# A change to a kernel

A Trainium2 kernel in raw Bass. Each change is traced through the code before it is run; then its result is given, and at the end why.

## The inputs

From the reference program:

~~~python
kernel_name = 'mk_adj_preln_d1_adj_512_c4a3c4'
_drawn_inputs = setup_inputs
def setup_inputs(seed: int = 0):
    np.random.seed(seed)
    _w = jnp.asarray
    def _rec_inputs():
        import jax
        import jax.numpy as jnp
        _gk = jax.random.key(seed)
        x = -0.0005963 + 1.001 * jax.random.normal(jax.random.fold_in(_gk, 1), (6144, 512), jnp.float32)
        _a = jax.random.bernoulli(jax.random.fold_in(_gk, 2), 0.00520833, (6144, 6144))
        _a = jnp.logical_or(_a, jnp.swapaxes(_a, -1, -2))
        _a = jnp.logical_or(_a, jnp.eye(6144, dtype=bool))
        adj = _a.astype(jnp.int32)
        return x, adj
    x, adj = _rec_inputs()
    def _L0_gnn_setup():
        import jax, jax.numpy as jnp
        import numpy as np
        N = 6144
        IN_FEATS = 512
        OUT_FEATS = 64
        NHEADS = 8
        ALPHA = 0.2
        NEG_BIG = -9000000000000000.0
        key = jax.random.key(seed)
        k_x, k_adj, k_w, k_a1, k_a2 = jax.random.split(key, 5)
        x = jax.random.normal(k_x, (N, IN_FEATS), dtype=jnp.float32)
        adj = jax.random.randint(k_adj, (N, N), 0, 2, dtype=jnp.int32)
        gain = 1.414
        bw = gain * np.sqrt(6.0 / (IN_FEATS + OUT_FEATS))
        W = jax.random.uniform(k_w, (NHEADS, IN_FEATS, OUT_FEATS), jnp.float32, -bw, bw)
        ba = gain * np.sqrt(6.0 / (OUT_FEATS + 1))
        a1 = jax.random.uniform(k_a1, (NHEADS, OUT_FEATS), jnp.float32, -ba, ba)
        a2 = jax.random.uniform(k_a2, (NHEADS, OUT_FEATS), jnp.float32, -ba, ba)
        return {'x': x, 'adj': adj, 'W': W, 'a1': a1, 'a2': a2}
    _L0_gnn_all = _L0_gnn_setup()
    _L0_gnn_in = {k: v for k, v in _L0_gnn_all.items() if k in ('W', 'a1', 'a2', )}
    del _L0_gnn_all
    return {
        "x": x,
        "adj": adj,
        "L0_gnn_W": _L0_gnn_in["W"],
        "L0_gnn_a1": _L0_gnn_in["a1"],
        "L0_gnn_a2": _L0_gnn_in["a2"],
    }
def setup_inputs(seed=0):
    import zlib
    import numpy as np
    out = dict(_drawn_inputs(seed))
    spreads = {}
    factors = {}
    for name, (base, spread) in spreads.items():
        noise = np.random.default_rng([zlib.crc32(name.encode()), seed]).standard_normal(out[name].shape)
        drawn = base * np.exp(spread * noise) if base else spread * noise
        out[name] = jnp.asarray(drawn.astype(out[name].dtype))
    for name, factor in factors.items():
        out[name] = (out[name] * factor).astype(out[name].dtype)
    return out
~~~

## The kernel

This version passes the check below. Parts that the changes do not touch are left out, as marked.

~~~python
import concourse.bass as bass
from concourse import mybir
from contextlib import ExitStack
def gat_kernel(nc, x, adj, w, a1, a2, out):
    dt = mybir.dt
    f32, f16, bf16, f8, i32, i16, u8, i8 = (dt.float32, dt.float16, dt.bfloat16, dt.float8e5, dt.int32,
                                           dt.int16, dt.uint8, dt.int8)
    ALU = mybir.AluOpType
    ACT = mybir.ActivationFunctionType
    AX = mybir.AxisListType
    N, D = x.shape
    H, _, F = w.shape
    P = 128
    KC = D // P
    HF = H * F
    FE = F + 1
    NU = N // (2 * P)
    NT = 2 * NU
    BT = 8
    NB = NT // BT
    BN = BT * P
    NS = NB * H
    UG = 8
    G = NU // UG
    RING = 4
    PART = 2 * 2 * 2 * FE
    CH = 4
    AC = CH * 2 * P
    NAC = N // AC
# ... lines 30 to 36 stand in the diff
    x_tiles = x.rearrange("(u j e) d -> u j e d", j=P, e=2)
    adj_tiles = adj.rearrange("(u j e) m -> u e j m", j=P, e=2)
    xb_tiles = x.rearrange("(b u j e) d -> b j u e d", u=BT // 2, j=P, e=2)
    out_tiles = out.rearrange("(b u j e) d -> b j u e d", u=BT // 2, j=P, e=2)
    with ExitStack() as ctx:
        def sb(name, shape, dtype):
            return ctx.enter_context(nc.sbuf_tensor(name, shape, dtype))
        def sem(name):
            return ctx.enter_context(nc.semaphore(name))
        def carve(region, at, shape, dtype, size):
            n = size
            for s in shape:
                n *= s
            piece = region[:, at:at + n].bitcast(dtype)
            if len(shape) > 1:
                names = "abcdef"[:len(shape)]
                piece = piece.rearrange(f"p ({' '.join(names)}) -> p {' '.join(names)}",
                                        **dict(zip(names, shape)))
            return piece, at + n
        AT_BYTES = 2 * NU * BN * 2
        arena = sb("arena", [P, AT_BYTES // 2 + NT * H * FE * 4], u8)
        adj_t, ring_at = carve(arena, 0, (2 * NU, BN), i16, 2)
        adj_t32, _ = carve(arena, 0, (2 * NU, BN // 2), i32, 4)
        hx, _ = carve(arena, AT_BYTES // 2, (NT, H, FE), f32, 4)
        parts, ring_at = carve(arena, ring_at, (2, CH, 2, 2, 2 * FE), f16, 2)
        s1b, ring_at = carve(arena, ring_at, (2, BN), f32, 4)
        cmp8, _ = carve(arena, ring_at, (RING, BN, 2), u8, 1)
        cmps, _ = carve(arena, ring_at, (RING, BN, 2), i8, 1)
        cmp32, ring_at = carve(arena, ring_at, (RING, BN // 2), i32, 4)
        b8, _ = carve(arena, ring_at, (RING, BN, 2), f8, 1)
        b32, ring_at = carve(arena, ring_at, (RING, BN // 2), i32, 4)
        c8, _ = carve(arena, ring_at, (RING, BN, 2), f8, 1)
        c32, ring_at = carve(arena, ring_at, (RING, BN // 2), i32, 4)
        sums, ring_at = carve(arena, ring_at, (BT, 2, FE), f32, 4)
        assert ring_at <= AT_BYTES // 2 + NT * H * FE * 4
        adj_in = sb("adj_in", [P, 2, AC], i32)
        mask = sb("mask", [P, N], u8)
        mask_units = mask[:, :].bitcast(bf16)
        neg_s2 = sb("neg_s2", [P, NT, H], f32)
        pattern = sb("pattern", [P, NU * H * 4], u8)
        pattern8 = pattern[:, :].bitcast(f8).rearrange("p (u h r e) -> p r e u h", h=H, r=2, e=2)
        pattern32 = pattern[:, :].bitcast(i32)
        coef = sb("coef", [P, H, NT, 2], f32)
        h_sum = sb("h_sum", [P, H, FE], f32)
        em = sb("em", [P, NT, H], f32)
        fm = sb("fm", [P, NT, H], f32)
        zero_col = sb("zero_col", [P, 1], f32)
        scratch = sb("scratch", [P, SCRATCH], u8)
        at = 0
        s_all, at = carve(scratch, at, (NT, 2 * H), f32, 4)
        h_colsum, at = carve(scratch, at, (HF,), f32, 4)
        keep = at
        xin, at = carve(scratch, at, (2, 2, D), f32, 4)
        w_sq, _ = carve(scratch, at, (KC, HF), f32, 4)
        hn_t, at = carve(scratch, at, (2, KC, 2, P), f32, 4)
        w_sb, at = carve(scratch, at, (KC, HF), f32, 4)
        v_sb, at = carve(scratch, at, (KC, 2 * H), f32, 4)
        assert at <= SCRATCH
        a_b, _ = carve(scratch, keep, (2, HF), f32, 4)
        wa, _ = carve(scratch, keep + 4096, (2, HF), f32, 4)
        at = keep
        temps = []
# ... lines 99 to 105 stand in the diff
        wsum, at4 = carve(scratch, at4, (BT, FE), f32, 4)
        fill, at4 = carve(scratch, at4, (BT, FE), f32, 4)
        att, at4 = carve(scratch, at4, (BT, F), f32, 4)
        attneg, at4 = carve(scratch, at4, (BT, F), f32, 4)
        attexp, at4 = carve(scratch, at4, (BT, F), f32, 4)
        empty, at4 = carve(scratch, at4, (BT,), f32, 4)
        inverse, at4 = carve(scratch, at4, (BT,), f32, 4)
        assert at4 <= SCRATCH
        ident = sb("ident", [P, P], f32)
        ones = ident
        small = sb("small", [P, 96], f32)
        stats = small[:, 0:12].rearrange("p (e s) -> p e s", e=2)
# ... lines 118 to 124 stand in the diff
        def own(engine, kind):
            engine.sem_inc(passed[kind], 1)
        def within(value, count):
            return nc.s_assert_within(value, 0, count - 1, skip_runtime_bounds_check_because=(
                "a shift of a loop's index, whose range is fixed, rounds down"))
        def halved(tile, count):
            return within(tile >> 1, count)
        def block_of(step):
            return within(step >> (H.bit_length() - 1), NB)
        def mask_chunk(slot, chunk):
            return nc.vector.tensor_scalar(mask[:, bass.ts(chunk, AC)], adj_in[:, slot, :], 0.0, float(TOP),
                                           ALU.is_gt, ALU.mult)
        def transpose_mask(sp, pairs, columns):
            return sp.dma_start_transpose(adj_t[:, pairs, columns].bitcast(bf16), mask_units)
        with ExitStack() as c1:
# ... lines 140 to 151 left out
            hnt_psum = sem1("hnt_psum")
            hnt_dve = sem1("hnt_dve")
            hnt_act = sem1("hnt_act")
            h_psum = sem1("h_psum")
            h_copied = sem1("h_copied")
            s_psum = sem1("s_psum")
            s_copied = sem1("s_copied")
            st_psum = sem1("st_psum")
            st_copied = sem1("st_copied")
            st_stored = [sem1(f"st_stored{k}") for k in range(2)]
            colsum_done = sem1("colsum_done")
            adj1_ready = [sem1(f"adj1_ready{k}") for k in range(2)]
# ... lines 164 to 169 stand in the diff
            def _(sp):
                for c in range(KC):
                    sp.dma_start(w_sb[:, c, :].rearrange("p (h f) -> p h f", f=F),
                                 w[:, c * P:(c + 1) * P, :].rearrange("h p f -> p h f")).then_inc(loaded, 16)
                sp.dma_start(a_b[:, 0, :], a1.rearrange("h f -> (h f)").partition_broadcast(P)).then_inc(loaded, 16)
                sp.dma_start(a_b[:, 1, :], a2.rearrange("h f -> (h f)").partition_broadcast(P)).then_inc(loaded, 16)
                sp.wait_ge(wa_summed, 2 * KC)
                with sp.Fori(0, NU // PI) as i:
# ... lines 178 to 183 stand in the diff
                            sp.wait_ge(mask1_ready, 2 + NAC * (2 * i + 1))
                            own(nc.sync, "sp")
                            transpose_mask(nc.sync, slice(0, NU), bass.ds(2 * i * P, P)).then_inc(tile1_moved, 16)
                        for _, c, q in unit_chunks(i, k):
                            sp.wait_ge(mask1_ready, q + 1)
                            sp.dma_start(adj_in[:, c % 2], adj_tiles[bass.ds(i, 1), k // 3, :, c * AC:(c + 1) * AC]
                                         .rearrange("u j m -> (u j) m")).then_inc(adj1_ready[c % 2], 16)
                    sp.wait_ge(mask1_ready, 2 + NAC * (2 * i + 2))
                    own(nc.sync, "sp")
                    transpose_mask(nc.sync, slice(0, NU), bass.ds((2 * i + 1) * P, P)).then_inc(tile1_moved, 16)
                for c in range(NAC):
                    sp.wait_ge(mask1_ready, NAC * BT + c + 1)
                    sp.dma_start(adj_in[:, c % 2], adj_tiles[BT // 2, BT % 2, :, c * AC:(c + 1) * AC]).then_inc(
                        adj1_ready[c % 2], 16)
            @block.gpsimd
            def _(pool):
                nc.gpsimd.memset(ident[:], 0.0).then_inc(setup, 1)
                pool.wait_ge(setup, 1)
                nc.gpsimd.affine_select(out=ident[:], in_=ident[:], compare_op=ALU.not_equal, fill=1.0, base=0,
                                        pattern=[[-1, P]], channel_multiplier=1).then_inc(consts, 1)
                nc.gpsimd.memset(hx[:, :, :, F:FE], 1.0).then_inc(consts, 1)
                nc.gpsimd.memset(h_colsum, 0.0).then_inc(colsum_done, 1)
                colsum = h_colsum.rearrange("p (h f) -> p h f", f=F)
                with pool.Fori(0, NU // PI) as i:
                    for k in range(PI):
                        n = PI * i + k
                        for e in range(2):
                            pool.wait_ge(h_copied, 2 + 2 * n + e + 1)
                            pool.wait_ge(colsum_done, 2 * n + e + 1)
                            nc.gpsimd.tensor_tensor(colsum, colsum, hx[:, bass.ds(2 * n + e, 1), :, 0:F].rearrange(
                                "p t h f -> p (t h) f"), ALU.add).then_inc(colsum_done, 1)
            @block.vector
            def _(dve):
                nc.vector.sem_inc(mask1_ready, 2)
                nc.vector.sem_inc(hnt_dve, 1)
                nc.vector.sem_inc(s_copied, 1)
                nc.vector.sem_inc(tile1_moved, 16)
                nc.vector.memset(zero_col[:], 0.0).then_inc(consts, 1)
                dve.wait_ge(loaded, 16 * (KC + 2))
                for c in range(KC):
                    for a in range(2):
# ... lines 225 to 227 left out
                        nc.vector.tensor_tensor(wa[:, a, :], w_sb[:, c, :], a_b[:, a, :], ALU.mult).then_inc(
                            wa_ready, 1)
                        dve.wait_ge(wa_ready, m + 1)
                        nc.vector.tensor_reduce(v_sb[:, c, a * H:(a + 1) * H], wa[:, a, :].rearrange(
                            "p (h f) -> p h f", f=F), AX.X, ALU.add).then_inc(wa_summed, 1)
                def statistics(i, k):
                    n = PI * i + k
                    dve.wait_ge(x_ready[k % 2], 16 * (PI // 2 * i + k // 2 + 1))
                    for e in range(2):
                        nc.vector.bn_stats(stats[:, e, :], xin[:, k % 2, e, :]).then_inc(stat_steps, 1)
                    for e in range(2):
                        dve.wait_ge(stat_steps, 5 * n + 1 + e)
                        own(nc.vector, "dve")
                        nc.vector.bn_aggr(mv[:, e, :], stats[:, e, :]).then_inc(stat_steps, 1)
                    dve.wait_ge(stat_steps, 5 * n + 4)
                    nc.vector.tensor_scalar(sd, mv[:, :, 1], EPS, None, ALU.add).then_inc(stat_steps, 1)
                    dve.wait_ge(sd_ready, n + 1)
                    nc.vector.reciprocal(rstd, sd).then_inc(norm_ready, 1)
# ... lines 246 to 268 stand in the diff
                    mask_chunk(c % 2, c).then_inc(mask1_ready, 1)
            @block.scalar
            def _(act):
                nc.scalar.sem_inc(hnt_act, 1)
                nc.scalar.sem_inc(h_copied, 2)
                nc.scalar.sem_inc(st_copied, 1)
                for k in range(2):
                    nc.scalar.sem_inc(st_stored[k], 16)
                act.wait_ge(consts, 3)
                def normalise(i, k):
                    n = PI * i + k
                    act.wait_ge(stat_steps, 5 * n + 5)
                    nc.scalar.activation(sd, sd, ACT.Sqrt, bias=zero_col[:, 0:1]).then_inc(sd_ready, 1)
                    act.wait_ge(norm_ready, 2 * n + 2)
# ... lines 283 to 315 stand in the diff
                    n = PI * i + k
                    for e in range(2):
                        pe.wait_ge(hn_ready, 2 * n + e + 1)
                        pe.wait_ge(hnt_act if e else hnt_dve, n + 1)
                        for c in range(KC):
# ... lines 321 to 353 stand in the diff
            partial = sem2("partial")
            reduced = sem2("reduced")
            shifted = sem2("shifted")
            exps = sem2("exps")
            lengths = sem2("lengths")
            bounded = sem2("bounded")
# ... lines 360 to 362 left out
            s1_all = s_all[:, :, 0:H]
            s2_all = s_all[:, :, H:2 * H]
            e_exp, f_exp, tgt, pow2, inv2 = temps
            def over_tiles(col):
                return col[:, None, :].broadcast_to([P, NT, H])
            @block.tensor
            def _(pe):
                pe.wait_ge(partial, 3)
                for c in range(KC):
                    last = nc.tensor.matmul(bank[1][:, :], ones[:, :], w_sq[:, c, :], start=(c == 0),
                                            stop=(c == KC - 1))
                last.then_inc(sums_psum, 1)
                nc.tensor.matmul(bank[0][:, :], ones[:, :], h_colsum, start=True, stop=True).then_inc(sums_psum, 1)
            @block.gpsimd
            def _(pool):
                pool.wait_ge(partial, 1)
                nc.gpsimd.partition_all_reduce(m2, m2p, P, bass.bass_isa.ReduceOp.max).then_inc(reduced, 1)
# ... lines 380 to 395 left out
            def _(dve):
# ... lines 397 to 403 left out
                nc.vector.tensor_tensor(w_sq, w_sb, w_sb, ALU.mult).then_inc(partial, 1)
                nc.vector.memset(ones[:, :], 1.0).then_inc(partial, 1)
                nc.vector.tensor_scalar(neg_s2[:, :, :], s2_all, -1.0, None, ALU.mult)
                dve.wait_ge(sums_psum, 1)
                nc.vector.tensor_reduce(h_bound, bank[1][:, :].rearrange("p (h f) -> p h f", f=F), AX.X,
                                        ALU.max).then_inc(lengths, 1)
                dve.wait_ge(reduced, 1)
                nc.vector.tensor_tensor(e_exp, s2_all, over_tiles(m2), ALU.subtract).then_inc(shifted, 1)
                step(nc.vector.tensor_tensor(tgt, s1_all, over_tiles(m2), ALU.add))
                nc.vector.tensor_scalar(pow2, tgt, 1.0 - SLOPE, 0.0, ALU.mult, ALU.min).then_inc(shifted, 1)
                nc.vector.tensor_scalar(inv2, tgt, SLOPE - 1.0, 0.0, ALU.mult, ALU.min).then_inc(shifted, 1)
# ... lines 415 to 417 left out
                step(nc.vector.tensor_scalar(cscale, cscale, 8192.0, None, ALU.mult))
                dve.wait_ge(exps, 4)
                nc.vector.tensor_tensor(fm[:, :, :], f_exp, over_tiles(cscale), ALU.mult)
                step(nc.vector.tensor_scalar(e_exp, e_exp, 32768.0, None, ALU.mult))
# ... lines 422 to 425 left out
                step(nc.vector.tensor_tensor(e_exp, e_exp, inv2, ALU.mult))
                nc.vector.tensor_tensor(em[:, :, :], e_exp, over_tiles(cscale), ALU.mult)
# ... lines 428 to 432 left out
                nc.vector.memset(h_sum[:, :, F:FE], float(N))
                nc.vector.tensor_copy(h_sum[:, :, 0:F], bank[0][:, :].rearrange("p (h f) -> p h f", f=F))
        with ExitStack() as c3:
            def sem3(name):
                return c3.enter_context(nc.semaphore(name))
            scaled_ready = [sem3("e_scaled"), sem3("f_scaled")]
            high_ready = [sem3("e_high"), sem3("f_high")]
            low_ready = [sem3("e_low"), sem3("f_low")]
            parts_stored = [sem3(f"parts_stored{k}") for k in range(2)]
            block = c3.enter_context(nc.Block())
            def factor(of, u):
                return of[:, bass.ds(2 * u, 2), :, None].broadcast_to([P, 2, H, FE])
            def part(slot, which, low):
# ... lines 446 to 470 stand in the diff
                    nc.scalar.sem_inc(parts_stored[k], 16)
                with act.Fori(0, NU // 2) as i:
# ... lines 473 to 488 stand in the diff
                    sp.wait_ge(parts_stored[k], 16 * (NU // 2 + 1))
        s1_ready = sem("s1_ready")
        parts_ready = [sem(f"parts_ready{j}") for j in range(2)]
        adj_ready = [sem(f"adj_ready{j}") for j in range(2)]
        mask_ready = sem("mask_ready")
        tile_moved = sem("tile_moved")
        cmp_act = sem("cmp_act")
        cmp_dve = sem("cmp_dve")
        b_ready = sem("b_ready")
        c_ready = sem("c_ready")
        pair_done = sem("pair_done")
        sums_ready = sem("sums_ready")
# ... lines 501 to 504 left out
        exp_ready = sem("exp_ready")
        pool_steps = sem("pool_steps")
        res_loaded = sem("res_loaded")
        res_stored = sem("res_stored")
        block = ctx.enter_context(nc.Block())
        PD0 = 2 * CH
# ... lines 511 to 516 stand in the diff
            return 2 * (k + 1) - sum(d <= k for d in DVE_CMP)
        def dve_count(k):
            return sum(d <= k for d in DVE_CMP)
        @block.sync
        def _(sp):
            sp.dma_start(s1b[:, 0, :], s1t_dram[0, 0:BN].partition_broadcast(P)).then_inc(s1_ready, 16)
            def step(s, with_adj, moves, with_s1):
                if with_s1:
                    sp.wait_ge(c_ready, RING + NU * s)
                    sp.wait_ge(s1_ready, 16 * (s + 1))
                    own(nc.sync, "sp")
                    nxt = s + 1
                    sp.dma_start(s1b[:, bass.ds(nxt & 1, 1), :].rearrange("p a n -> p (a n)"),
                                 s1t_dram[bass.ds(nxt & (H - 1), 1), bass.ds(block_of(nxt) * BN, BN)].rearrange(
                                     "a n -> (a n)").partition_broadcast(P)).then_inc(s1_ready, 16)
                def group(g):
                    for j in range(2):
                        sp.wait_ge(pair_done, UG * (G * s + g) + CH * j + CH)
                        own(nc.sync, "sp")
                        sp.dma_start(parts[:, j].rearrange("p u e x c -> p u (e x c)"),
                                     parts_dram[bass.ds(s & (H - 1), 1), bass.ds(UG * g + CH * j, CH)].rearrange(
                                         "h u p c -> p (h u) c")).then_inc(parts_ready[j], 16)
                        if with_adj:
                            sp.wait_ge(mask_ready, NAC + NAC * s + 2 * g + j - 1)
                            own(nc.sync, "sp")
                            tile = s + BT + 1
                            sp.dma_start(adj_in[:, j], adj_tiles[bass.ds(halved(tile, NT // 2), 1),
                                         bass.ds(tile & 1, 1), :, bass.ds((2 * g + j) * AC, AC)].rearrange(
                                             "u e j m -> (u e j) m")).then_inc(adj_ready[j], 16)
                group(0)
                if moves:
                    sp.wait_ge(mask_ready, NAC * (s + 1))
                    sp.wait_ge(c_ready, RING + NU * s)
                    own(nc.sync, "sp")
                    half = (block_of(s) + 1) & 1
                    transpose_mask(nc.sync, bass.ds(half * NU, NU), bass.ds((s & (BT - 1)) * P, P)).then_inc(
                        tile_moved, 16)
                with sp.Fori(1, G) as g:
                    group(g)
            with sp.Fori(0, MASKED) as s:
                step(s, True, True, True)
            step(MASKED, False, True, True)
            with sp.Fori(MOVED, NS - 1) as s:
# ... lines 560 to 562 left out
        def _(act):
            def compare(s, g, k):
                act.wait_ge(c_ready, NU * s + UG * g + k + 1)
                for e in range(2):
                    if e == 0 or k not in DVE_CMP:
                        nc.scalar.activation(
                            cmps[:, k % RING, :, e], s1b[:, bass.ds(s & 1, 1), :].rearrange("p a n -> p (a n)"),
                            ACT.Sign, bias=neg_s2[:, bass.ds((UG * g + k) * 2 + e, 1), bass.ds(s & (H - 1), 1)]
                            .rearrange("p a b -> p (a b)"), scale=-1.0).then_inc(cmp_act, 1)
# ... lines 572 to 574 left out
            def step(s):
                act.wait_ge(s1_ready, 16 * (s + 1))
                with act.Fori(0, G) as g:
                    for k in range(UG):
                        compare(s, g, k)
            step(0)
            with act.Fori(1, NS) as s:
                step(s)
                exponent(s)
            exponent(NS)
        @block.vector
        def _(dve):
            nc.vector.sem_inc(c_ready, RING)
# ... lines 588 to 601 stand in the diff
                half = block_of(s) & 1
                adjacency = adj_t32[:, bass.ds(half * NU + UG * g + k, 1), :].rearrange("p a n -> p (a n)")
                nc.vector.scalar_tensor_tensor(
# ... lines 605 to 610 stand in the diff
            def take_sums(s):
                dve.wait_ge(pair_done, PD0 + NU * s)
                dve.wait_ge(sums_taken, s)
                for t in range(BT):
                    nc.vector.tensor_reduce(sums[:, t], bank[t][:, 0:2 * HALF].rearrange(
                        "p (x l f) -> p x f l", x=2, l=2), AX.X, ALU.add).then_inc(sums_ready, 1)
            def invert(n):
                dve.wait_ge(wsum_ready, n)
                nc.vector.reciprocal(inverse, wsum[:, :, F]).then_inc(inverse_ready, 1)
            def next_mask(s, g, j):
                dve.wait_ge(adj_ready[j], 16 * (G * s + g + 1))
                dve.wait_ge(tile_moved, 16 * (s + 2))
                mask_chunk(j, 2 * g + j).then_inc(mask_ready, 1)
            def step(s, masks, moved, before):
                dve.wait_ge(s1_ready, 16 * (s + 1))
                dve.wait_ge(tile_moved, 16 * (moved + 1))
                for k in range(UG):
                    pair(s, 0, k)
                    if k == 2 and before:
# ... lines 630 to 632 left out
                if before:
                    invert(s)
                with dve.Fori(1, G) as g:
                    for k in range(UG):
# ... lines 637 to 640 left out
            with dve.Fori(1, MASKED) as s:
                step(s, True, s, True)
            step(MASKED, False, MASKED, True)
            with dve.Fori(MOVED, NS) as s:
                step(s, False, MOVED, True)
            take_sums(NS)
            invert(NS)
        @block.tensor
# ... lines 649 to 678 stand in the diff
        def _(pool):
            nc.gpsimd.sem_inc(sums_taken, 1)
            STEPS = 7
            sums_flat = sums.rearrange("p t x f -> p (t x) f")
            with pool.Fori(0, NB) as b:
                pool.dma_start(res.rearrange("p (u e) d -> p u (e d)", e=2),
                               xb_tiles[bass.ds(b, 1)].rearrange("b j u e d -> (b j) u (e d)")).then_inc(
                                   res_loaded, 16)
                with pool.Fori(0, H) as h:
                    s = H * b + h
# ... lines 689 to 691 left out
                    pool.wait_ge(sums_ready, 8 + 8 * (s + 1))
                    nc.gpsimd.tensor_tensor(sums_flat, sums_flat, coef[:, bass.ds(h, 1), bass.ds(BT * b, BT), :]
                                            .rearrange("p a t x -> p (a t x)")[:, :, None].broadcast_to(
                                                [P, 2 * BT, FE]), ALU.mult).then_inc(pool_steps, 1)
# ... lines 696 to 699 left out
                    own(nc.gpsimd, "pool")
                    nc.gpsimd.tensor_scalar(empty, wsum[:, :, F], 0.0, None, ALU.is_equal).then_inc(sums_taken, 1)
                    pool.wait_ge(sums_taken, s + 2)
                    nc.gpsimd.tensor_tensor(fill, h_sum[:, bass.ds(h, 1), :].broadcast_to([P, BT, FE]),
                                            empty[:, :, None].broadcast_to([P, BT, FE]), ALU.mult).then_inc(
# ... lines 705 to 708 left out
                    nc.gpsimd.tensor_tensor(att, wsum[:, :, 0:F], inverse[:, :, None].broadcast_to([P, BT, F]),
                                            ALU.mult).then_inc(pool_steps, 1)
                    after(4)
                    own(nc.gpsimd, "pool")
# ... lines 713 to 719 left out
                    cols = res[:, :, bass.ds(h * F, F)]
                    nc.gpsimd.tensor_tensor(cols, cols, att, ALU.add).then_inc(pool_steps, 1)
                    after(7)
                pool.dma_start(out_tiles[bass.ds(b, 1)].rearrange("b j u e d -> (b j) u (e d)"),
# ... lines 724 to 742 left out
~~~

## The check

Each version is built for the chip and then run in the instruction-level simulator with its race detector on. The run must end, and the outputs must be finite and agree with the reference within bounds. A version can fail by a data race, a semaphore race, a deadlock, NaN or inf, wrong values, a read of memory that it has not written, or a refusal by the build. The simulator fills memory that was never written with NaN and refuses most reads of bytes that still belong to an earlier tile.

## Change 1, to the kernel above

~~~diff
--- before.py
+++ after.py
@@ -30,7 +30,7 @@
     TOP = 0x78
     SLOPE = 0.2
     EPS = 1e-5
-    SCRATCH = 32 * 1024
+    SCRATCH = 33 * 1024 + 512
     PI = 6
     s1t_dram = nc.dram_tensor("s1t_dram", (H, N), f32).ap()
     parts_dram = nc.dram_tensor("parts_dram", (H, NU, P, PART), f16).ap()
@@ -99,7 +99,7 @@
         for _ in range(5):
             tmp, at = carve(scratch, at, (NT, H), f32, 4)
             temps.append(tmp)
-        scaled, at3 = carve(scratch, 0, (2, 2, H, FE), f32, 4)
+        scaled, at3 = carve(scratch, 0, (2, 2, 2, H, FE), f32, 4)
         staged, at3 = carve(scratch, at3, (2, H, 2, 2, 2 * FE), f16, 2)
         assert at3 <= SCRATCH
         res, at4 = carve(scratch, 0, (BT, D), f32, 4)
@@ -118,7 +118,7 @@
         mv = small[:, 12:16].rearrange("p (e s) -> p e s", e=2)
         sd, rstd, nmr = small[:, 16:18], small[:, 18:20], small[:, 20:22]
         m2p, m2, h_bound, cscale = (small[:, 24 + 8 * i:32 + 8 * i] for i in range(4))
-        s1t_sb = sb("s1t_sb", [H, 2, 2 * P], f32)
+        st_sb = sb("st_sb", [2 * H, 2, 2 * P], f32)
         bank = [ctx.enter_context(nc.psum_tensor(f"bank{i}", [P, 512], f32)) for i in range(8)]
         HALF = 2 * FE
         passed = {kind: sem(f"passed_{kind}") for kind in ("sp", "act", "pe", "dve", "pool")}
@@ -164,6 +164,8 @@
             mask1_ready = sem1("mask1_ready")
             tile1_moved = sem1("tile1_moved")
             block = c1.enter_context(nc.Block())
+            def following(i, k):
+                return (i, k + 1) if k + 1 < PI else (i + 1, 0)
             def unit_chunks(i, k):
                 return [(2 * i + k // 3, c, NAC * (2 * i + k // 3) + c) for c in (2 * (k % 3), 2 * (k % 3) + 1)]
             @block.sync
@@ -178,6 +180,7 @@
                     for k in range(PI):
                         n = PI * i + k
                         sp.wait_ge(hnt_psum, 2 * n + 2)
+                        own(nc.sync, "sp")
                         sp.dma_start(xin[:, k % 2], x_tiles[bass.ds(n, 1)].rearrange("u j e d -> (u j) e d")).then_inc(
                             x_ready[k % 2], 16)
                         if k == 3:
@@ -246,23 +249,31 @@
                     dve.wait_ge(norm_ready, 2 * n + 1)
                     nc.vector.scalar_tensor_tensor(out=nmr, in0=mv[:, :, 0], scalar=-1.0, in1=rstd,
                                                    op0=ALU.mult, op1=ALU.mult).then_inc(norm_ready, 1)
-                with dve.Fori(0, NU // PI) as i:
-                    statistics(i, 0)
+                def copy_hnt(i, k):
+                    n = PI * i + k
+                    dve.wait_ge(hnt_psum, 4 + 2 * n + 1)
+                    dve.wait_ge(h_psum, 2 * n + 2)
+                    nc.vector.tensor_copy(hn_t[:, k % 2, :, 0, :], bank[0][:, :].rearrange(
+                        "p (c j) -> p c j", c=KC)).then_inc(hnt_dve, 1)
+                def pairs(i, final):
                     for k in range(PI):
                         n = PI * i + k
-                        dve.wait_ge(hnt_psum, 4 + 2 * n + 1)
-                        dve.wait_ge(st_psum, n + 1)
-                        nc.vector.tensor_copy(hn_t[:, k % 2, :, 0, :], bank[0][:, :].rearrange(
-                            "p (c j) -> p c j", c=KC)).then_inc(hnt_dve, 1)
-                        if k + 1 < PI:
-                            statistics(i, k + 1)
+                        if not (final and k == PI - 1):
+                            statistics(*following(i, k))
                         for tile, c, q in unit_chunks(i, k):
                             dve.wait_ge(adj1_ready[c % 2], 16 * (NAC // 2 * tile + c // 2 + 1))
                             dve.wait_ge(tile1_moved, 16 * (tile + 1))
                             mask_chunk(c % 2, c).then_inc(mask1_ready, 1)
+                        if not (final and k == PI - 1):
+                            copy_hnt(*following(i, k))
                         dve.wait_ge(s_psum, n + 1)
                         nc.vector.tensor_copy(s_all[:, bass.ds(2 * n, 2), :], bank[4][:, 0:4 * H].rearrange(
                             "p (e a) -> p e a", e=2)).then_inc(s_copied, 1)
+                statistics(0, 0)
+                copy_hnt(0, 0)
+                with dve.Fori(0, NU // PI - 1) as i:
+                    pairs(i, False)
+                pairs(NU // PI - 1, True)
                 for c in range(NAC):
                     dve.wait_ge(adj1_ready[c % 2], 16 * (NAC // 2 * BT + c // 2 + 1))
                     dve.wait_ge(tile1_moved, 16 * (BT + 1))
@@ -283,33 +294,43 @@
                     for e in range(2):
                         nc.scalar.activation(xin[:, k % 2, e, :], xin[:, k % 2, e, :], ACT.Relu,
                                              bias=nmr[:, e:e + 1], scale=rstd[:, e:e + 1]).then_inc(hn_ready, 1)
-                with act.Fori(0, NU // PI) as i:
-                    normalise(i, 0)
+                def copy_hnt(i, k):
+                    n = PI * i + k
+                    act.wait_ge(hnt_psum, 4 + 2 * n + 2)
+                    act.wait_ge(h_psum, 2 * n + 2)
+                    nc.scalar.copy(hn_t[:, k % 2, :, 1, :], bank[1][:, :].rearrange(
+                        "p (c j) -> p c j", c=KC)).then_inc(hnt_act, 1)
+                def copy_h(n, e):
+                    act.wait_ge(h_psum, 4 + 2 * n + e + 1)
+                    nc.scalar.copy(hx[:, bass.ds(2 * n + e, 1), :, 0:F].rearrange("p t h f -> p (t h) f"),
+                                   bank[2 + e][:, :].rearrange("p (h f) -> p h f", f=F)).then_inc(h_copied, 1)
+                def pairs(i, final):
                     for k in range(PI):
                         n = PI * i + k
-                        act.wait_ge(hnt_psum, 4 + 2 * n + 2)
+                        if not (final and k == PI - 1):
+                            normalise(*following(i, k))
                         act.wait_ge(st_psum, n + 1)
-                        nc.scalar.copy(hn_t[:, k % 2, :, 1, :], bank[1][:, :].rearrange(
-                            "p (c j) -> p c j", c=KC)).then_inc(hnt_act, 1)
-                        if k + 1 < PI:
-                            normalise(i, k + 1)
-                        for e in range(2):
-                            act.wait_ge(h_psum, 2 * n + e + 1)
-                            nc.scalar.copy(hx[:, bass.ds(2 * n + e, 1), :, 0:F].rearrange("p t h f -> p (t h) f"),
-                                           bank[2 + e][:, :].rearrange("p (h f) -> p h f", f=F)).then_inc(h_copied, 1)
-                        act.wait_ge(st_psum, 2 + n + 1)
                         act.wait_ge(st_stored[k % 2], 16 * (PI // 2 * i + k // 2 + 1))
-                        nc.scalar.copy(s1t_sb[:, k % 2, :], bank[5][0:H, 0:2 * P]).then_inc(st_copied, 1)
+                        nc.scalar.copy(st_sb[:, k % 2, :], bank[5][0:2 * H, 0:2 * P]).then_inc(st_copied, 1)
                         act.wait_ge(st_copied, n + 2)
                         own(nc.scalar, "act")
-                        act.dma_start(s1t_dram[:, bass.ds(n * (2 * P), 2 * P)], s1t_sb[:, k % 2, :]).then_inc(
+                        act.dma_start(s1t_dram[:, bass.ds(n * (2 * P), 2 * P)], st_sb[0:H, k % 2, :]).then_inc(
                             st_stored[k % 2], 16)
+                        copy_h(n, 0)
+                        if not (final and k == PI - 1):
+                            copy_hnt(*following(i, k))
+                        copy_h(n, 1)
+                normalise(0, 0)
+                copy_hnt(0, 0)
+                with act.Fori(0, NU // PI - 1) as i:
+                    pairs(i, False)
+                pairs(NU // PI - 1, True)
                 for k in range(2):
                     act.wait_ge(st_stored[k], 16 * (NU // 2 + 1))
             @block.tensor
             def _(pe):
                 nc.tensor.sem_inc(hnt_psum, 4)
-                nc.tensor.sem_inc(st_psum, 2)
+                nc.tensor.sem_inc(h_psum, 4)
                 pe.wait_ge(consts, 3)
                 pe.wait_ge(wa_summed, 2 * KC)
                 def transposes(i, k):
@@ -321,33 +342,34 @@
                             last = nc.tensor.transpose(bank[e][:, c * P:(c + 1) * P],
                                                        xin[:, k % 2, e, c * P:(c + 1) * P], ident[:])
                         last.then_inc(hnt_psum, 1)
-                def products(i, k):
-                    n = PI * i + k
-                    pe.wait_ge(hnt_dve, n + 2)
-                    pe.wait_ge(hnt_act, n + 2)
-                    pe.wait_ge(s_copied, n + 1)
-                    for e in range(2):
+                def pairs(i, final):
+                    for k in range(PI):
+                        n = PI * i + k
+                        pe.wait_ge(hnt_dve, n + 2)
+                        pe.wait_ge(hnt_act, n + 2)
+                        pe.wait_ge(st_copied, n + 1)
                         for c in range(KC):
-                            last = nc.tensor.matmul(bank[4][:, e * 2 * H:(e + 1) * 2 * H], hn_t[:, k % 2, c, e, :],
-                                                    v_sb[:, c, :], start=(c == 0), stop=(c == KC - 1))
-                    last.then_inc(s_psum, 1)
-                    for e in range(2):
-                        pe.wait_ge(h_copied, 2 * n + e + 1)
-                        for c in range(KC):
-                            last = nc.tensor.matmul(bank[2 + e][:, :], hn_t[:, k % 2, c, e, :], w_sb[:, c, :],
+                            last = nc.tensor.matmul(bank[5][0:2 * H, 0:2 * P], v_sb[:, c, :], hn_t[:, k % 2, c, :, :],
                                                     start=(c == 0), stop=(c == KC - 1))
-                        last.then_inc(h_psum, 1)
-                    pe.wait_ge(st_copied, n + 1)
-                    for c in range(KC):
-                        last = nc.tensor.matmul(bank[5][0:H, 0:2 * P], v_sb[:, c, 0:H], hn_t[:, k % 2, c, :, :],
-                                                start=(c == 0), stop=(c == KC - 1))
-                    last.then_inc(st_psum, 1)
-                with pe.Fori(0, NU // PI) as i:
-                    transposes(i, 0)
-                    for k in range(PI):
-                        if k + 1 < PI:
-                            transposes(i, k + 1)
-                        products(i, k)
+                        last.then_inc(st_psum, 1)
+                        for e in range(2):
+                            pe.wait_ge(h_copied, 2 * n + e + 1)
+                            for c in range(KC):
+                                last = nc.tensor.matmul(bank[2 + e][:, :], hn_t[:, k % 2, c, e, :], w_sb[:, c, :],
+                                                        start=(c == 0), stop=(c == KC - 1))
+                            last.then_inc(h_psum, 1)
+                            if e == 0 and not (final and k == PI - 1):
+                                transposes(*following(i, k))
+                        pe.wait_ge(st_copied, n + 2)
+                        pe.wait_ge(s_copied, n + 1)
+                        for e in range(2):
+                            last = nc.tensor.transpose(bank[4][:, e * 2 * H:(e + 1) * 2 * H],
+                                                       st_sb[:, k % 2, e * P:(e + 1) * P], ident[0:2 * H, 0:2 * H])
+                        last.then_inc(s_psum, 1)
+                transposes(0, 0)
+                with pe.Fori(0, NU // PI - 1) as i:
+                    pairs(i, False)
+                pairs(NU // PI - 1, True)
         with ExitStack() as c2:
             def sem2(name):
                 return c2.enter_context(nc.semaphore(name))
@@ -446,25 +468,35 @@
                 return staged[:, slot, :, :, which, low * FE:(low + 1) * FE].rearrange("p h e f -> p e h f")
             @block.gpsimd
             def _(pool):
-                nc.gpsimd.sem_inc(scaled_ready[1], 1)
-                with pool.Fori(0, NU) as u:
-                    pool.wait_ge(low_ready[1], u + 1)
-                    nc.gpsimd.tensor_tensor(scaled[:, 1], hx[:, bass.ds(2 * u, 2)], factor(fm, u), ALU.mult).then_inc(
-                        scaled_ready[1], 1)
+                nc.gpsimd.sem_inc(low_ready[1], 2)
+                with pool.Fori(0, NU // 2) as i:
+                    for k in range(2):
+                        u = 2 * i + k
+                        pool.wait_ge(low_ready[1], u + 1)
+                        nc.gpsimd.tensor_tensor(scaled[:, k, 1], hx[:, bass.ds(2 * u, 2)], factor(fm, u),
+                                                ALU.mult).then_inc(scaled_ready[1], 1)
+                    pool.wait_ge(high_ready[1], 2 * i + 2)
+                    pool.wait_ge(low_ready[1], 2 * i + 3)
+                    nc.gpsimd.tensor_tensor(part(1, 1, 1), scaled[:, 1, 1], part(1, 1, 0),
+                                            ALU.subtract).then_inc(low_ready[1], 1)
             @block.vector
             def _(dve):
-                for which in range(2):
-                    nc.vector.sem_inc(low_ready[which], 1)
+                nc.vector.sem_inc(low_ready[0], 2)
                 with dve.Fori(0, NU // 2) as i:
                     for k in range(2):
                         u = 2 * i + k
                         dve.wait_ge(low_ready[0], u + 1)
-                        nc.vector.tensor_tensor(scaled[:, 0], hx[:, bass.ds(2 * u, 2)], factor(em, u),
+                        nc.vector.tensor_tensor(scaled[:, k, 0], hx[:, bass.ds(2 * u, 2)], factor(em, u),
                                                 ALU.mult).then_inc(scaled_ready[0], 1)
-                        for which in (1, 0):
-                            dve.wait_ge(high_ready[which], u + 1)
-                            nc.vector.tensor_tensor(part(k, which, 1), scaled[:, which], part(k, which, 0),
-                                                    ALU.subtract).then_inc(low_ready[which], 1)
+                    for k in range(2):
+                        u = 2 * i + k
+                        if k == 0:
+                            dve.wait_ge(high_ready[1], u + 1)
+                            nc.vector.tensor_tensor(part(0, 1, 1), scaled[:, 0, 1], part(0, 1, 0),
+                                                    ALU.subtract).then_inc(low_ready[1], 1)
+                        dve.wait_ge(high_ready[0], u + 1)
+                        nc.vector.tensor_tensor(part(k, 0, 1), scaled[:, k, 0], part(k, 0, 0),
+                                                ALU.subtract).then_inc(low_ready[0], 1)
             @block.scalar
             def _(act):
                 for k in range(2):
@@ -473,16 +505,16 @@
                     for k in range(2):
                         u = 2 * i + k
                         act.wait_ge(parts_stored[k], 16 * (i + 1))
-                        for which, before in ((1, 1), (0, 0)):
-                            act.wait_ge(scaled_ready[which], u + 1 + before)
-                            nc.scalar.copy(part(k, which, 0), scaled[:, which]).then_inc(high_ready[which], 1)
+                        for which in (1, 0):
+                            act.wait_ge(scaled_ready[which], u + 1)
+                            nc.scalar.copy(part(k, which, 0), scaled[:, k, which]).then_inc(high_ready[which], 1)
             @block.sync
             def _(sp):
                 with sp.Fori(0, NU // 2) as i:
                     for k in range(2):
                         u = 2 * i + k
                         for which in range(2):
-                            sp.wait_ge(low_ready[which], u + 2)
+                            sp.wait_ge(low_ready[which], u + 3)
                         sp.dma_start(parts_dram[:, bass.ds(u, 1)].rearrange("h u p c -> p (h u) c"),
                                      staged[:, k].rearrange("p h e x c -> p h (e x c)")).then_inc(parts_stored[k], 16)
                 for k in range(2):
@@ -511,6 +543,7 @@
         MASKED = NS - BT - 1
         MOVED = NS - BT
         DVE_CMP = (1, 4, 7)
+        FIRST = 2
         MASK_AT = (5, 7)
         ACT_N = 2 * UG - len(DVE_CMP)
         def act_count(k):
@@ -588,14 +621,15 @@
             nc.vector.sem_inc(mask_ready, NAC)
             nc.vector.sem_inc(sums_ready, 8)
             nc.vector.sem_inc(tile_moved, 16)
+            def compare(s, g, k):
+                nc.vector.tensor_scalar(
+                    cmp8[:, k % RING, :, 1], s1b[:, bass.ds(s & 1, 1), :].rearrange("p a n -> p (a n)"),
+                    neg_s2[:, bass.ds((UG * g + k) * 2 + 1, 1), bass.ds(s & (H - 1), 1)].rearrange("p a b -> p (a b)"),
+                    255.0, ALU.is_gt, ALU.mult).then_inc(cmp_dve, 1)
             def pair(s, g, k):
                 now = UG * (G * s + g) + k
                 slot = k % RING
                 if k in DVE_CMP:
-                    nc.vector.tensor_scalar(cmp8[:, slot, :, 1], s1b[:, bass.ds(s & 1, 1), :].rearrange(
-                        "p a n -> p (a n)"), neg_s2[:, bass.ds((UG * g + k) * 2 + 1, 1),
-                                                    bass.ds(s & (H - 1), 1)].rearrange("p a b -> p (a b)"), 255.0,
-                        ALU.is_gt, ALU.mult).then_inc(cmp_dve, 1)
                     dve.wait_ge(cmp_dve, len(DVE_CMP) * (G * s + g) + dve_count(k))
                 dve.wait_ge(cmp_act, ACT_N * (G * s + g) + act_count(k))
                 dve.wait_ge(pair_done, PD0 - RING + now + 1)
@@ -605,6 +639,8 @@
                     out=b32[:, slot, :], in0=cmp32[:, slot, :],
                     scalar=pattern32[:, bass.ds((UG * g + k) * H + (s & (H - 1)), 1)], in1=adjacency,
                     op0=ALU.bitwise_and, op1=ALU.bitwise_and).then_inc(b_ready, 1)
+                if k + 1 in DVE_CMP:
+                    compare(s, g, k + 1)
                 nc.vector.scalar_tensor_tensor(
                     out=c32[:, slot, :], in0=cmp32[:, slot, :], scalar=-1, in1=adjacency,
                     op0=ALU.bitwise_xor, op1=ALU.bitwise_and).then_inc(c_ready, 1)
@@ -649,30 +685,39 @@
         def _(pe):
             nc.tensor.sem_inc(pair_done, PD0)
             def step(s):
-                def group(g, first, final):
-                    for k in range(UG):
-                        now = UG * (G * s + g) + k
-                        if k % CH == 0:
-                            pe.wait_ge(parts_ready[k // CH], 16 * (G * s + g + 1))
-                        pe.wait_ge(b_ready, now + 1)
-                        pe.wait_ge(c_ready, RING + now + 1)
-                        own(nc.tensor, "pe")
+                def wait_for(g, k):
+                    now = UG * (G * s + g) + k
+                    if k % CH == 0:
+                        pe.wait_ge(parts_ready[k // CH], 16 * (G * s + g + 1))
+                    pe.wait_ge(b_ready, now + 1)
+                    pe.wait_ge(c_ready, RING + now + 1)
+                    own(nc.tensor, "pe")
+                def products(k, e, t, start, stop):
+                    for which, of in enumerate((b8, c8)):
+                        last = nc.tensor.matmul(
+                            bank[t][:, which * HALF:(which + 1) * HALF], of[:, k % RING, t * P:(t + 1) * P, e],
+                            parts[:, k // CH, k % CH, e, which, :], start=start and which == 0,
+                            stop=stop and which == 1, skip_group_check=True)
+                    return last
+                def pairs(g, ks, final=False):
+                    for k in ks:
+                        wait_for(g, k)
                         for e in range(2):
                             for t in range(BT):
-                                if first and k == 0 and e == 0:
-                                    pe.wait_ge(sums_ready, 8 * s + t + 1)
-                                    own(nc.tensor, "pe")
-                                for which, of in enumerate((b8, c8)):
-                                    last = nc.tensor.matmul(
-                                        bank[t][:, which * HALF:(which + 1) * HALF],
-                                        of[:, k % RING, t * P:(t + 1) * P, e], parts[:, k // CH, k % CH, e, which, :],
-                                        start=(first and k == 0 and e == 0 and which == 0),
-                                        stop=(final and k == UG - 1 and e == 1 and which == 1),
-                                        skip_group_check=True)
+                                last = products(k, e, t, False, final and k == UG - 1 and e == 1)
                         last.then_inc(pair_done, 1)
-                group(0, True, False)
+                for k in range(FIRST):
+                    wait_for(0, k)
+                for t in range(BT):
+                    pe.wait_ge(sums_ready, 8 * s + t + 1)
+                    own(nc.tensor, "pe")
+                    for k in range(FIRST):
+                        for e in range(2):
+                            last = products(k, e, t, k == 0 and e == 0, False)
+                last.then_inc(pair_done, FIRST)
+                pairs(0, range(FIRST, UG))
                 with pe.Fori(1, G) as g:
-                    group(g, False, False)
+                    pairs(g, range(UG))
             with pe.Fori(0, NS) as s:
                 step(s)
         @block.gpsimd
~~~

### Trace

1. The hunks in order.
 - `SCRATCH` becomes 34304 bytes.
 - `scaled` gains a slot dimension.
 - `s1t_sb` [8,2,256] becomes `st_sb` [16,2,256].
 - `following(i, k)` is new, and an `own` is added before the `xin` load.
 - DVE phase 1: `statistics` and `copy_hnt` run one pair ahead, across loop trips, and the last trip is peeled.
 - ACT phase 1: the same shift, with `st_sb` copied first and `copy_h` split.
 - PE phase 1: bank 5 now gets all 16 rows, bank 4 gets two transposes of `st_sb`, and `h_psum` is seeded with 4 in place of `st_psum` with 2.
 - Phase 3: `scaled` has slots, and Pool takes the odd `which=1` low part; `low_ready[1]` is raised by two engines.
 - Main phase: `FIRST = 2`, DVE `compare` moves earlier, and PE runs its first two pairs bank by bank.

2. Space. `scaled` is 8·8·65·4 = 16640 and `staged` 64·130·2 = 16640, together 33280 ≤ 34304. The SBUF sum is: arena 148992, adj_in 8192, mask 6144, neg_s2 1536, pattern 768, coef 3072, h_sum 2080, em and fm 3072, zero_col 4, scratch 34304, ident 512, small 384, st_sb 2048. That makes 211108 bytes. The usable space that the Trainium skill's SBUF page gives is about 208 KiB, so about 1,700 bytes remain before padding. Printed allocations fit; any in omitted lines cannot be counted.

3. PE operands. The bank 5 matmul takes `v_sb[:, c, :]` [128,16] and `hn_t` [128,256] and writes [16,256] fp32, 1 KiB in one bank. The transpose takes `st_sb` [16,128] with `ident[0:16, 0:16]` and gives [128,16]. Row order s1 then s2 becomes column order s1 then s2, which `s_all` expects. The second transpose into bank 4 may clear written bits but not data, and nothing accumulates there. These operands are sound.

4. Can ACT overwrite an `st_sb` slot still read by PE? ACT's copy for pair n waits `st_psum >= n+1`. The st matmul of n follows the `st_sb` transposes of n-2 in PE's program. The Trainium skill's TensorE page says matmuls complete in program order, so the count covers those reads. The DMA reader is covered by `st_stored`: for n=2 it waits 32 = 16 seed + DMA of n=0.

5. `hn_t` slot reuse: `copy_hnt` for n waits `h_psum >= 2n+2`. With seed 4, pair n-2 ends at 4+2(n-2)+2 = 2n+2. For n=2 that is 6, both h products of pair 0, and the st matmul precedes them. Bank 0 and bank 1 reuse: `transposes` waits `n+1` on `hnt_dve` and `hnt_act`, seed 1, so copy n-1 is complete. Bank 4: `s_copied >= n+1` covers the copy of n-1. Bank 5: `st_copied >= n+1` likewise.

6. Does the shift starve any engine inside a trip? Take i=0, k=2 on DVE.
 - `statistics(0, 3)` waits `x_ready[1] >= 16*(0+1+1)` = 32, the loads of n=1 and n=3.
 - SP issues the load of n=3 after the chunk loads of k=2, which need masks through k=1, and before the `if k == 3:` wait.
 - The load also waits `hnt_psum >= 8`, the transposes of n=1, which PE issues in pair 0.

 Progress holds for k=0 to 4.

7. The trip boundary, i=0, k=5. DVE's `pairs` first runs `statistics(*following(i, k))`, and `following(0, 5)` is (1, 0). That waits `x_ready[k % 2]` at `16 * (PI // 2 * i + k // 2 + 1)` = 16·(3+0+1) = 64. Slot 0 loads so far are n=0, 2, 4, which give 48. The missing 16 come from `x_tiles[bass.ds(6, 1)]`, issued by SP at i=1, k=0.

8. What stands before that load on SP? After the k loop of i=0 come `sp.wait_ge(mask1_ready, 2 + NAC * (2 * i + 2))`, the `own` and the `transpose_mask`, at the indentation of `for k in range(PI):`. For i=0 the wait is for 2+12 = 14.

9. The value of `mask1_ready` at that point: DVE seeds 2, and pairs k=0 to 4 each mask two chunks, so it is 12. Chunks 4 and 5 of tile 1, belonging to k=5, are masked by the `for tile, c, q in unit_chunks(i, k)` loop, which now follows `statistics(1, 0)` in DVE's program. DVE therefore waits for `x_ready[0] = 64` while SP waits for `mask1_ready = 14`, and each increment lies behind the other's wait.

10. Could another instruction break the cycle? Only `mask_chunk(...).then_inc(mask1_ready, 1)` and the seed raise `mask1_ready`. The only printed load that raises `x_ready` is the `xin` one at index n. The old code ran `statistics(i, 0)` at the head of a trip, after the earlier trip's masks, so the same SP wait was harmless. The `final` guard skips only the last trip's look-ahead; trips i=0, 1, 2 all have it. The cycle closes at the first boundary whatever the timing.

11. Do the other engines reach a failure earlier? ACT in pair 5 sits in `normalise(1, 0)` at `stat_steps >= 35`, which waits on DVE. PE finishes st of n=5 and h e=0, then waits `hn_ready` for n=6. Pool waits for `h_copied`. All of them stop behind DVE, and their accesses until then to `st_sb`, `hn_t` and banks 0, 1, 4 and 5 are ordered by steps 4 and 5.

12. Phase 3, briefly. `low_ready[1]` starts at 2. DVE's even-unit increment gives 2i+3, and Pool waits exactly that before its own, giving 2i+4. Could DVE's next increment overtake Pool's? It needs `high_ready[1] >= 2i+3`, hence Pool's next `scaled` product, queued after Pool's subtract. Pool's own wait for that product does not cover the subtract's completion, so the order rests on the Pool queue. This point stays open, and it is met only after phase 1.

13. Main phase, briefly. `compare(s, g, k + 1)` writes slot (k+1)%4, last read by DVE's own pair four back. It precedes the `c_ready` increment of pair k, so the `s1b` reload wait at `RING + NU * s` still covers its read. PE's `pair_done` rises by 2 after t=7, and DVE needs the first of those only at its fifth pair. No cycle appears there.

14. Weighing: the DVE and SP cycle at the first phase-1 trip boundary is certain on every schedule and is met before phases 3 and main. The build has no printed reason to refuse. The forecast is a deadlock, with SP waiting for 14 on `mask1_ready` at 12 and DVE waiting for 64 on `x_ready[0]` at 48.

Verdict before the run: it deadlocks (chance of passing: 3 in 100).

### Result

The version deadlocked.

~~~text
DeadlockException: Deadlock detected!
simulate(): machine quiescent with 8 timeline(s) still parked — deadlock:
  Core 0: DVE waits for SP, SP waits for DVE.
  The program has branches, so an instruction said to be still to come may never run.
  Core 0: DVE is stuck at I-878 (BNStats, kernel.py:240): x_ready0 (Sem110) is 48 and must be >= 64. SP I-76 (DMACopy, kernel.py:184) adds 16 on each pass of its loop, and SP is stuck in that loop at I-262; 2 more instructions would add to it.
  Core 0: SP is stuck at I-262 (EventSemaphore, just before kernel.py:138): mask1_ready (Sem130) is 12 and must be >= 14. DVE I-618 (TensorScalarPtr, kernel.py:135) adds 1 on each pass of its loop, and DVE is stuck in that loop at I-878; 29 more instructions would add to it.
  Core 0: PL is stuck at I-476 (RegisterAlu, just before kernel.py:216): h_copied (Sem120) is 12 and must be >= 13. ACT I-1152 (TensorCopy, kernel.py:305) adds 1 on each pass of its loop, and ACT is stuck in that loop at I-1413; 23 more instructions would add to it.
  Core 0: ACT is stuck at I-1413 (Activation, kernel.py:292): stat_steps (Sem112) is 30 and must be >= 35. DVE I-572 (BNStats, kernel.py:240) adds 1 on each pass of its loop, and DVE is stuck in that loop at I-878; 54 more instructions would add to it.
  Core 0: PE is stuck at I-1828 (RegisterAlu, just before kernel.py:342): hn_ready (Sem115) is 12 and must be >= 13. ACT I-1127 (Activation, kernel.py:295) adds 1 on ea
~~~

## Trying a fix

Steps 7 to 10 found it: DVE waits for `x_ready0` 64 at 48, SP for `mask1_ready` 14 at 12. SP must issue the next trip's first `xin` load before that wait, keeping DVE's look-ahead; the last trip, having no successor, must be peeled.

~~~diff
--- before.py
+++ after.py
@@ -177,11 +177,12 @@
                 sp.dma_start(a_b[:, 1, :], a2.rearrange("h f -> (h f)").partition_broadcast(P)).then_inc(loaded, 16)
                 sp.wait_ge(wa_summed, 2 * KC)
-                with sp.Fori(0, NU // PI) as i:
+                def load(i, k):
+                    n = PI * i + k
+                    sp.wait_ge(hnt_psum, 2 * n + 2)
+                    own(nc.sync, "sp")
+                    sp.dma_start(xin[:, k % 2], x_tiles[bass.ds(n, 1)].rearrange("u j e d -> (u j) e d")).then_inc(
+                        x_ready[k % 2], 16)
+                def pairs(i, final):
                     for k in range(PI):
-                        n = PI * i + k
-                        sp.wait_ge(hnt_psum, 2 * n + 2)
-                        own(nc.sync, "sp")
-                        sp.dma_start(xin[:, k % 2], x_tiles[bass.ds(n, 1)].rearrange("u j e d -> (u j) e d")).then_inc(
-                            x_ready[k % 2], 16)
                         if k == 3:
                             sp.wait_ge(mask1_ready, 2 + NAC * (2 * i + 1))
@@ -192,7 +193,13 @@
                             sp.dma_start(adj_in[:, c % 2], adj_tiles[bass.ds(i, 1), k // 3, :, c * AC:(c + 1) * AC]
                                          .rearrange("u j m -> (u j) m")).then_inc(adj1_ready[c % 2], 16)
+                        if not (final and k == PI - 1):
+                            load(*following(i, k))
                     sp.wait_ge(mask1_ready, 2 + NAC * (2 * i + 2))
                     own(nc.sync, "sp")
                     transpose_mask(nc.sync, slice(0, NU), bass.ds((2 * i + 1) * P, P)).then_inc(tile1_moved, 16)
+                load(0, 0)
+                with sp.Fori(0, NU // PI - 1) as i:
+                    pairs(i, False)
+                pairs(NU // PI - 1, True)
                 for c in range(NAC):
                     sp.wait_ge(mask1_ready, NAC * BT + c + 1)
~~~

At the first boundary the load of pair 6 needs `hnt_psum` 14, reached by the transposes of pair 4, and `mask1_ready` 12, so DVE gets 64, masks two chunks and releases the wait for 14. Within a trip the order of loads stays as it was. The peeled trip adds no load past pair 23. The remaining risk is a fault hidden until now, chiefly `low_ready[1]`, which two engines raise in phase 3. Chance of passing: 80 in 100.

The patched version failed with a data race.

~~~text
RaceCondition: Single-core race (core 0)
WRITE(arena) without proper synchronization with prior op READ(arena) which is DVE instruction #375, but this WRITE is only synchronized with DVE instructions through #374.
Prior Instruction I-3148 : DVE TensorScalarPtr out=[dt.int32@arena_set+32800:[[37248, 128], [1, 512]]] in=[dt.int32@arena_set+28704:[[37248, 128], [1, 512]], -1, dt.int32@arena_set:[[37248, 128], [1, 512]]] op0=AluOpType.bitwise_xor reverse0=False op1=AluOpType.bitwise_and reverse1=False apply_transpose=False is_tensor_scalar_addr=False is_scalar_tensor_tensor=True is_tensor_tensor_scan=False negate_second_output=False  update:S[c_ready]++1
[cut]
~~~

### A second try, on top of the first

The first deadlock is gone; a fault it hid now shows, in the main phase. DVE #375 is pair 0's `c32` operation, reading `cmp32` slot 0. The message is cut before naming the WRITE; the code points to `compare(s, g, 4)`, issued in pair 3 into slot 0. Before the change `compare` 1 followed that read, so pair 1's `cmp_dve` wait covered it. Now `compare` 1 precedes it, likely as #374, and the wait stops there; `pair_done` in pair 3 reaches only four pairs back, one too few. `compare` 7 has the same gap behind pair 3's read. The repair must wait for the `c32` read four pairs before the compared pair: `c_ready` at `NU * s + UG * g + k + 1`, as ACT does, inside `compare` for all three.

~~~diff
--- before.py
+++ after.py
@@ -630,4 +630,5 @@
             nc.vector.sem_inc(tile_moved, 16)
             def compare(s, g, k):
+                dve.wait_ge(c_ready, NU * s + UG * g + k + 1)
                 nc.vector.tensor_scalar(
                     cmp8[:, k % RING, :, 1], s1b[:, bass.ds(s & 1, 1), :].rearrange("p a n -> p (a n)"),
~~~

With `c_ready` seeded at 4, the wait of `compare` 4 in the first group is 5, which pair 0's `c32` operation supplies, and that of `compare` 7 is 8, supplied by pair 3. Both stand earlier in DVE's own program, so no cycle arises, and only DVE raises the count. The earlier place of `compare` stays. A later fault in the main phase, such as one from the bank-by-bank start on PE, could still show. Chance of passing: 88 in 100.

The patched version passed the check.

The run confirms that the deadlock and the race are gone, in the check and not on a chip. The run of the first try had the SP hunks without the wait in `compare`, and it got past the deadlock. The patch cures both faults and keeps the look-ahead and the early `compare`. "SP must" is too strong, since the cycle can be cut at either wait. Calls 4 and 7 need the new wait; for call 1, pair 7's `cmp_dve` wait already covers pair 5's read. The message concerns slot 0 alone; for call 7 the need is read from the printed lines, without lines 637 to 640.

## Why change 1 failed

The deadlock's rule comes from the code: an increment placed behind a blocked wait in one engine's program never fires. Before the change, `statistics(i, 0)` opened a trip, after every mask of the earlier trip, so SP's wait could always be met. A chip would hang too (not run); the Trainium skill's page on debugging hangs names an unsatisfiable set of semaphore waits as a usual cause.

The race's rule is the check's: program order on DVE does not by itself order a write after an earlier read of the same bytes, and a wait on an increment attached to one of that engine's compute instructions covers, of that engine's work, only the instruction that raises it and those before it. Each `compare` used to follow the `c32` operation of the pair before it, so the `cmp_dve` wait covered that read as a by-product.

The trace in hindsight. The forecast of a deadlock was right, and steps 7 to 10 decided it. Step 11's parked engines agree. Step 2's space total could not include allocations in omitted lines; the program was built and simulated, so space was no bar.

Step 12's doubt about `low_ready[1]` was not reached in the first run; the patched version passed phase 3 with those lines unchanged, so the check accepts the order through Pool's queue.

Step 13 fell short. It was right that no cycle appears, but it took the slot's last read by DVE's own earlier pair as enough. The `compare` issued in pair 3 had no wait behind pair 0's `c32` read, and the race appeared once the deadlock was gone.

To carry over. When a stage is moved one pair ahead across a loop's back edge, find the load it waits for in the issuing engine's next trip, and check that every wait before that load can be met by increments that do not depend on the moved stage. When a write is moved ahead of another operation, check also which earlier reads its engine's waits still cover.
